# A change to a kernel

A Trainium2 kernel in raw Bass. Each change is traced through the code before it is run; then its result is given, and at the end why.

## The inputs

From the reference program:

~~~python
kernel_name = 'mk_adj_ffn_d1_adj_r2_e019e5'
_drawn_inputs = setup_inputs
def setup_inputs(seed: int=0):
    np.random.seed(seed)
    _w = jnp.asarray
    def _rec_inputs():
        import jax
        import jax.numpy as jnp
        _gk = jax.random.key(seed)
        x = -0.0005207 + 1.001 * jax.random.normal(jax.random.fold_in(_gk, 1), (8192, 128), jnp.float32)
        _a = jax.random.bernoulli(jax.random.fold_in(_gk, 2), 0.000488281, (8192, 8192))
        _a = jnp.logical_or(_a, jnp.swapaxes(_a, -1, -2))
        _a = jnp.logical_or(_a, jnp.eye(8192, dtype=bool))
        _af = _a.astype(jnp.float32)
        _af = _af * jax.random.uniform(jax.random.fold_in(_gk, 3), (8192, 8192), jnp.float32, 0.05, 1)
        adj = _af
        return (x, adj)
    x, adj = _rec_inputs()
    def _L0_gnn_setup():
        import jax, jax.numpy as jnp
        import numpy as np
        N = 4096
        F_IN = 128
        F_OUT = 128
        key = jax.random.key(seed)
        k1, k2, k3 = jax.random.split(key, 3)
        H = jax.random.normal(k1, (N, F_IN), dtype=jnp.float32)
        A_tilde = jax.random.uniform(k2, (N, N), dtype=jnp.float32)
        limit = np.sqrt(6.0 / (F_IN + F_OUT)).astype(np.float32)
        W = jax.random.uniform(k3, (F_IN, F_OUT), dtype=jnp.float32, minval=-limit, maxval=limit)
        return {'H': H, 'A_tilde': A_tilde, 'W': W}
    _L0_gnn_all = _L0_gnn_setup()
    _L0_gnn_in = {k: v for k, v in _L0_gnn_all.items() if k in ('W',)}
    del _L0_gnn_all
    def _L0_ffn_setup():
        import jax, jax.numpy as jnp
        import numpy as np
        B, K, D = (256, 16, 128)
        E = 32
        H = int(D * 0.25)
        key = jax.random.key(seed)
        ks = jax.random.split(key, 7)
        d_rs = D ** (-0.5)
        h_rs = H ** (-0.5)
        x = jax.random.normal(ks[0], (B, K, D), dtype=jnp.float32)
        router_w = jax.random.uniform(ks[1], (E, D), jnp.float32, -d_rs, d_rs)
        router_b = jax.random.uniform(ks[2], (E,), jnp.float32, -d_rs, d_rs)
        W1 = jax.random.uniform(ks[3], (E, D, H), jnp.float32, -h_rs, h_rs)
        b1 = jax.random.uniform(ks[4], (E, H), jnp.float32, -h_rs, h_rs)
        W2 = jax.random.uniform(ks[5], (E, H, D), jnp.float32, -d_rs, d_rs)
        b2 = jax.random.uniform(ks[6], (E, D), jnp.float32, -d_rs, d_rs)
        return {'x': x, 'router_w': router_w, 'router_b': router_b, 'W1': W1, 'b1': b1, 'W2': W2, 'b2': b2}
    _L0_ffn_all = _L0_ffn_setup()
    _L0_ffn_in = {k: v for k, v in _L0_ffn_all.items() if k in ('router_w', 'router_b', 'W1', 'b1', 'W2', 'b2')}
    del _L0_ffn_all
    return {'x': x, 'adj': adj, 'L0_gnn_W': _L0_gnn_in['W'], 'L0_ffn_router_w': _L0_ffn_in['router_w'], 'L0_ffn_router_b': _L0_ffn_in['router_b'], 'L0_ffn_W1': _L0_ffn_in['W1'], 'L0_ffn_b1': _L0_ffn_in['b1'], 'L0_ffn_W2': _L0_ffn_in['W2'], 'L0_ffn_b2': _L0_ffn_in['b2']}
def setup_inputs(seed=0):
    import zlib
    import numpy as np
    out = dict(_drawn_inputs(seed))
    spreads = {}
    factors = {'L0_ffn_b1': 4.286}
    for name, (base, spread) in spreads.items():
        noise = np.random.default_rng([zlib.crc32(name.encode()), seed]).standard_normal(out[name].shape)
        drawn = base * np.exp(spread * noise) if base else spread * noise
        out[name] = jnp.asarray(drawn.astype(out[name].dtype))
    for name, factor in factors.items():
        out[name] = (out[name] * factor).astype(out[name].dtype)
    return out
~~~

## The kernel

This version passes the check below.

~~~python
from contextlib import ExitStack
import concourse.bass as bass
from concourse import mybir
def gnn_ffn_kernel(nc, x, adj, gnn_w, router_w, router_b, w1, b1, w2, b2, out):
    F32, BF16 = mybir.dt.float32, mybir.dt.bfloat16
    ALU, ACT, AX = mybir.AluOpType, mybir.ActivationFunctionType, mybir.AxisListType
    N, D = x.shape
    E, _, HID = w1.shape
    P = 128
    SQ = 32
    A = B = P // SQ
    G = A * B
    ROWS = G * SQ
    STRIPS = N // ROWS
    TQ = 4
    QS = STRIPS // TQ
    HB = B // 2
    CW = HB * TQ * SQ
    KEEP = [4] * 4 + [3] * 7 + [2] * 5
    EC = P // HID
    SLICES = E // EC
    EPS = 1e-5
    BIG = 1e30
    RAW = 3
    SLOTS = 20
    SLOTS2 = 13
    BANKS1, BANKS2 = 5, 4
    ACT_GROUPS = 11
    LOOK = 10
    SLACK = 6
    LATE = 4
    def kept(s, t):
        return t <= s + KEEP[s]
    chunks1 = [(s, q, h) for s in range(STRIPS) for q in reversed(range(QS)) for h in range(2)]
    order2 = [s for s in reversed(range(STRIPS)) if not kept(s, STRIPS - 1)]
    chunks2 = [(s, q, h) for s in order2 for q in range(QS) if not kept(s, TQ * q + TQ - 1) for h in range(2)]
    chunks = chunks1 + chunks2
    def pieces_of(n):
        s, q, h = chunks[n]
        return [(s, t, h) for t in range(TQ * q, TQ * q + TQ) if kept(s, t) == (n < len(chunks1))]
    turned_order = [p for n in range(len(chunks)) for p in pieces_of(n)]
    landed = {p: i for i, p in enumerate(turned_order)}
    left = {s: [p for p in turned_order if p[0] == s and p[1] < s] for s in range(STRIPS)}
    column = {s: [(r, s, h) for r in range(s + 1) if kept(r, s) for h in range(2)] for s in range(STRIPS)}
    phase1 = [p for s in range(STRIPS) for p in left[s] + column[s]]
    phase2 = turned_order[len(phase1):]
    product = phase1 + phase2
    N1 = len(phase1)
    place = {p: i for i, p in enumerate(product)}
    def ends(part):
        found = {}
        for p in part:
            found[p[0]] = (found.get(p[0], (p,))[0], p)
        return found
    opens = {f for part in (phase1, phase2) for f, _ in ends(part).values()}
    done_1 = {s: place[l] + 1 for s, (_, l) in ends(phase1).items()}
    done_2 = {s: place[l] + 1 for s, (_, l) in ends(phase2).items()}
    closes = {l for part in (phase1, phase2) for _, l in ends(part).values()}
    before = {s: place[(left[s] + column[s])[max(0, len(left[s]) - LATE)]] for s in range(STRIPS)}
    slots = [("turned", k, len(product)) for k in range(SLOTS)]
    slots += [("g", s, before[s]) for s in range(0, STRIPS, 2)]
    slots += [("prod", s, done_1[s]) for s in range(0, STRIPS, 2)]
    slot_of, slot_free = {}, {}
    last = dict.fromkeys(slots, -1)
    reached = 0
    for i, p in enumerate(turned_order):
        while landed[product[reached]] < i:
            reached += 1
        free = [k for k in slots if place[p] < k[2] and (i < N1 or k[1] < SLOTS2)]
        k = min(free, key=lambda k: (0, k[2]) if last[k] < reached - SLACK else (1, last[k]))
        slot_of[p], slot_free[p] = k, last[k] + 1
        last[k] = place[p]
    saved_1 = {s: s + 1 for s in range(STRIPS)}
    saved_2 = {s: STRIPS + 1 + i for i, s in enumerate(order2)}
    save_at = {}
    for s in range(STRIPS):
        save_at.setdefault(max(t for t in range(STRIPS) if kept(s, t)) + 1, []).append(s)
    ffn = [s for s in range(STRIPS) if s not in order2] + order2
    start = [(len(phase2) - 1) * n // (STRIPS - 1) for n in range(STRIPS)]
    STEP = (0, 3, 5, 7, 9)
    for n, s in enumerate(ffn):
        assert s not in order2 or start[n] >= done_2[s] - 1 - N1
    steps_at = {}
    QUARTERS = 4
    for n in range(STRIPS):
        if 0 < n < STRIPS:
            steps_at.setdefault(start[n], []).append(("emit", n - 1))
        for k, d in enumerate(STEP[:4]):
            steps_at.setdefault(start[n] + d, []).append((("message", "flip", "route", "choose")[k], n))
        for c in range(QUARTERS):
            steps_at.setdefault(start[n] + STEP[4], []).append(("experts", n, c))
    end = len(phase2) - 1
    assert start[-1] == end and start[-2] + STEP[3] < end
    for i in [i for i in steps_at if i >= start[-2] + STEP[4]]:
        del steps_at[i]
    m, n = STRIPS - 2, STRIPS - 1
    steps_at[end] = [("message", n), ("experts", m, 0), ("experts", m, 1), ("flip", n), ("experts", m, 2),
                     ("route", n), ("experts", m, 3), ("choose", n), ("emit", m)]
    steps_at[end] += [("experts", n, c) for c in range(QUARTERS)] + [("emit", n)]
    steps_at[start[-2] + STEP[0]] = [("emit", m - 1), ("message", m)]
    TAIL = end + 1
    adj_v = adj.rearrange("(q g t r) c -> q t r g c", q=QS, g=G, t=TQ, r=SQ)
    x_v = x.rearrange("(q a b t r) f -> q t a r b f", q=QS, a=A, b=B, t=TQ, r=SQ)
    out_v = out.rearrange("(q a b t r) f -> q t a r b f", q=QS, a=A, b=B, t=TQ, r=SQ)
    ctx = ExitStack()
    with ctx:
        def sb(name, shape, dt=F32):
            return ctx.enter_context(nc.sbuf_tensor(name, shape, dt))
        def sem(name):
            return ctx.enter_context(nc.semaphore(name))
        raw = sb("raw", [P, RAW, G, CW])
        turned = sb("turned", [P, SLOTS, HB, ROWS])
        g = sb("g", [P, STRIPS, B, D])
        prod = sb("prod", [P, STRIPS, ROWS])
        rowscale = sb("rowscale", [P, STRIPS, B])
        root = sb("root", [P, B])
        part = sb("part", [P, 2, G, 2 * QS])
        part_q = sb("part_q", [P, G])
        ident = sb("ident", [P, P])
        quads = sb("quads", [P, A, SQ])
        eps = sb("eps", [P, 1])
        w_sb = sb("w_sb", [P, D])
        rw_nat = sb("rw_nat", [E, D])
        rw_t = sb("rw_t", [P, E])
        rb = sb("rb", [P, E])
        b1_nat = sb("b1_nat", [SLICES, P])
        b1_t = sb("b1_t", [P, SLICES])
        b2_sb = sb("b2_sb", [3 * E, D])
        b2_rest = sb("b2_rest", [3 * E, D])
        b2_part = sb("b2_part", [3 * E, 3, D], BF16)
        b2_sum = sb("b2_sum", [3 * E, D], BF16)
        off = sb("off", [E, E, HID], BF16)
        count = sb("count", [P, B, E])
        xs = sb("xs", [P, 2, B, D])
        stats = sb("stats", [P, B, 6])
        mv = sb("mv", [P, B, 2])
        rstd = sb("rstd", [P, 2, B])
        y_t1 = sb("y_t1", [P, B * P])
        best = sb("best", [P, B])
        first = sb("first", [P, B])
        def spare(k, at, size):
            return turned[:, SLOTS2 + k, :, :].rearrange("p b r -> p (b r)")[:, at:at + size]
        w1_sb = spare(0, 0, E * HID).rearrange("p (e h) -> p e h", e=E)
        w2_sb = spare(1, 0, SLICES * D).rearrange("p (c d) -> p c d", c=SLICES)
        hid = spare(2, 0, 2 * B * P).rearrange("p (k r) -> p k r", k=2)
        x1 = spare(3, 0, 2 * B * D).rearrange("p (k b d) -> p k b d", k=2, b=B)
        y_t = [y_t1[:, :], spare(4, 0, B * P)]
        y = spare(6, 0, B * D).rearrange("p (b d) -> p b d", b=B)
        hot_t = [spare(5, k * B * P // 2, B * P // 2).bitcast(BF16)[0:3 * E, :] for k in range(2)]
        logit, hit = (spare(4, B * P + k * B * E, B * E).rearrange("p (b e) -> p b e", b=B) for k in range(2))
        onehot = spare(5, B * P, 3 * B * E).rearrange("p (b k e) -> p b k e", b=B, k=3)
        def slot(p):
            kind, k, _ = slot_of[p]
            if kind == "turned":
                return turned[:, k, :, :]
            return prod[:, k:k + HB, :] if kind == "prod" else g[:, k:k + HB, :, :].rearrange("p k b d -> p k (b d)")
        banks = [ctx.enter_context(nc.psum_tensor(f"bank{i}", [P, 512], F32)) for i in range(8)]
        open_1, open_2 = banks[0:4] + banks[6:7], banks[0:4]
        pz = banks[4:6]
        po = banks[6]
        pm = banks[7]
        raw_in = [sem(f"raw_in{i}") for i in range(RAW)]
        raw_summed = sem("raw_summed")
        raw_by_act = sem("raw_by_act")
        piece_turned = sem("piece_turned")
        piece_used = sem("piece_used")
        prod_saved = sem("prod_saved")
        const_pool = sem("const_pool")
        const_dma = sem("const_dma")
        experts_in = sem("experts_in")
        const_turned = sem("const_turned")
        const_kept = sem("const_kept")
        x_in = [sem(f"x_in{i}") for i in range(2)]
        norm_var = sem("norm_var")
        norm_root = sem("norm_root")
        ln_ready = sem("ln_ready")
        ln_turned = sem("ln_turned")
        ln_t_kept = sem("ln_t_kept")
        xw_ready = sem("xw_ready")
        sums_part = sem("sums_part")
        sums_full = sem("sums_full")
        sums_root = sem("sums_root")
        g_ready = sem("g_ready")
        dve_chain = sem("dve_chain")
        b2_split = sem("b2_split")
        f_prod_turned = sem("f_prod_turned")
        f_msg = sem("f_msg")
        f_y = sem("f_y")
        f_y_turned = sem("f_y_turned")
        f_y_t = sem("f_y_t")
        f_logits = sem("f_logits")
        f_onehot = sem("f_onehot")
        f_hot_turned = sem("f_hot_turned")
        f_hot = sem("f_hot")
        f_z = sem("f_z")
        f_hid = sem("f_hid")
        f_o_part = sem("f_o_part")
        f_ffn_t = sem("f_ffn_t")
        f_out_turned = sem("f_out_turned")
        f_res = sem("f_res")
        stored = [sem(f"stored{i}") for i in range(2)]
        def as_read(bank):
            return bank[:, :].rearrange("p (a b r) -> p a b r", a=A, b=B)
        def by_share(v):
            return v.rearrange("p (b a r) -> p a b r", a=A, b=B)
        CONST_DMAS = 7
        CHUNK_IN = 16 * A
        block = ctx.enter_context(nc.Block())
        @block.sync
        def _(sp):
            for n, (s, q, h) in enumerate(chunks):
                if n >= RAW:
                    m = n - RAW
                    if pieces_of(m):
                        sp.wait_ge(piece_turned, landed[pieces_of(m)[-1]] + 1)
                    else:
                        sp.wait_ge(raw_summed, m + 1)
                    if m < len(chunks1):
                        sp.wait_ge(raw_by_act, ACT_GROUPS * (m + 1))
                for a in range(A):
                    col = (q * A + a) * 2 * CW + h * CW
                    sp.dma_start(raw[SQ * a:SQ * a + SQ, n % RAW, :, :],
                                 adj_v[s // TQ, s % TQ, :, :, col:col + CW]).then_inc(raw_in[n % RAW], 16)
        @block.gpsimd
        def _(pool):
            pool.memset(ident[:, :], 0.0).then_inc(const_pool, 1)
            pool.memset(quads[:, :, :], 0.0).then_inc(const_pool, 1)
            pool.memset(off[:, :, :], 0.0).then_inc(const_pool, 1)
            pool.memset(eps[:, :], EPS).then_inc(const_pool, 1)
            pool.wait_ge(const_pool, 4)
            pool.iota(count[:, :, :], pattern=[[0, B], [1, E]], base=-E, channel_multiplier=0,
                      allow_small_or_imprecise_dtypes=True).then_inc(const_pool, 1)
            pool.affine_select(out=ident[:, :], in_=ident[:, :], compare_op=ALU.not_equal, fill=1.0, base=0,
                               pattern=[[-1, P]], channel_multiplier=1).then_inc(const_pool, 1)
            pool.affine_select(out=off[:, :, :], in_=off[:, :, :], compare_op=ALU.is_equal, fill=-BIG, base=0,
                               pattern=[[1, E], [0, HID]], channel_multiplier=-1).then_inc(const_pool, 1)
            for a in range(A):
                pool.affine_select(out=quads[:, :, :], in_=quads[:, :, :], compare_op=ALU.not_equal, fill=1.0,
                                   base=-SQ * a, pattern=[[0, A], [-1, SQ]], channel_multiplier=1)\
                    .then_inc(const_pool, 1)
                pool.wait_ge(const_pool, 8 + a)
            def load_x(k, s):
                if 2 <= k < STRIPS + 2:
                    pool.wait_ge(ln_turned, k - 1)
                elif k >= 2:
                    pool.wait_ge(f_y, k - 1 - STRIPS)
                for a in range(A):
                    pool.dma_start(xs[SQ * a:SQ * a + SQ, k % 2, :, :], x_v[s // TQ, s % TQ, a])\
                        .then_inc(x_in[k % 2], 16)
            for s in range(STRIPS):
                load_x(s, s)
            load_x(STRIPS, ffn[0])
            pool.wait_ge(piece_used, N1)
            pool.dma_start(w1_sb, w1.rearrange("e d h -> d e h")).then_inc(experts_in, 16)
            pool.dma_start(w2_sb, w2.rearrange("(c e) h d -> (e h) c d", e=EC)).then_inc(experts_in, 16)
            for n in range(STRIPS):
                if n + 1 < STRIPS:
                    load_x(STRIPS + n + 1, ffn[n + 1])
                s = ffn[n]
                pool.wait_ge(f_res, n + 1)
                for a in range(A):
                    pool.dma_start(out_v[s // TQ, s % TQ, a], x1[SQ * a:SQ * a + SQ, n % 2, :, :])\
                        .then_inc(stored[n % 2], 16)
            for i in range(2):
                pool.wait_ge(stored[i], STRIPS // 2 * A * 16)
        @block.scalar
        def _(act):
            act.dma_start(w_sb[:, :], gnn_w).then_inc(const_dma, 16)
            act.dma_start(rw_nat[:, :], router_w).then_inc(const_dma, 16)
            act.dma_start(b1_nat[:, :], b1.rearrange("(c e) h -> c (e h)", e=EC)).then_inc(const_dma, 16)
            for k in range(3):
                act.dma_start(b2_sb[E * k:E * k + E, :], b2).then_inc(const_dma, 16)
            act.dma_start(rb[:, :], router_b.rearrange("(o e) -> o e", o=1).broadcast_to((P, E)))\
                .then_inc(const_dma, 16)
            act.wait_ge(const_turned, 1)
            nc.scalar.activation(rw_t[:, :], pm[:, 0:E], ACT.Copy)
            nc.scalar.activation(b1_t[:, :], pm[:, E:E + SLICES], ACT.Copy).then_inc(const_kept, 1)
            act.wait_ge(const_pool, 4)
            def norm_root_(k):
                act.wait_ge(norm_var, k + 1)
                if k >= 2:
                    act.wait_ge(ln_ready if k <= STRIPS else f_y,
                                k - 1 if k <= STRIPS else k - 1 - STRIPS)
                nc.scalar.activation(rstd[:, k % 2, :], mv[:, :, 1], ACT.Sqrt, bias=eps[:, 0:1])\
                    .then_inc(norm_root, 1)
            def turned_ln(s):
                act.wait_ge(ln_turned, s + 1)
                if s >= 1:
                    act.wait_ge(xw_ready, s)
                nc.scalar.activation(y_t[0], pz[0][:, :], ACT.Copy).then_inc(ln_t_kept, 1)
            def save(s):
                act.wait_ge(piece_used, done_1[s])
                nc.scalar.activation(by_share(prod[:, s, :]), as_read(open_1[s % BANKS1]), ACT.Copy).then_inc(prod_saved, 1)
            discard = [pm[:, i * CW:i * CW + CW] for i in range(2)]
            act.wait_ge(const_kept, 1)
            norm_root_(0)
            for n, (s, q, h) in enumerate(chunks1):
                act.wait_ge(raw_in[n % RAW], CHUNK_IN * (n // RAW + 1))
                if h == 0 and q == QS - 1 and s >= 2:
                    act.wait_ge(sums_part, s - 1)
                for i in range(ACT_GROUPS):
                    k = ACT_GROUPS * n + i
                    if k >= 2:
                        act.wait_ge(raw_by_act, k - 1)
                    nc.scalar.activation(discard[k % 2], raw[:, n % RAW, i, :], ACT.Copy,
                                         accum_out=part[:, s % 2, i, 2 * q + h:2 * q + h + 1])\
                        .then_inc(raw_by_act, 1)
                if h == 1 and q == QS - 1 and s + 1 < STRIPS:
                    norm_root_(s + 1)
                if h == 0 and q == 1:
                    turned_ln(s)
                    for r in save_at.get(s, []):
                        save(r)
                if h == 1 and q == 0:
                    act.wait_ge(sums_full, s + 1)
                    for a in range(A):
                        ins = nc.scalar.activation(root[SQ * a:SQ * a + SQ, :],
                                                   pz[0][SQ * a:SQ * a + SQ, B * a:B * a + B], ACT.Sqrt)
                    ins.then_inc(sums_root, 1)
            for r in save_at[STRIPS]:
                save(r)
            def message(n):
                s = ffn[n]
                act.wait_ge(f_prod_turned, n + 1)
                if n >= 2:
                    act.wait_ge(stored[n % 2], n // 2 * A * 16)
                for b in range(B):
                    ins = nc.scalar.activation(x1[:, n % 2, b, :], pm[:, b * D:b * D + D], ACT.Relu,
                                               scale=rowscale[:, s, b:b + 1])
                ins.then_inc(f_msg, 1)
                norm_root_(STRIPS + n)
            def flip(n):
                act.wait_ge(f_y_turned, n + 1)
                nc.scalar.activation(y_t[n % 2], pm[:, :], ACT.Copy).then_inc(f_y_t, 1)
            def choose(n):
                act.wait_ge(f_hot_turned, n + 1)
                nc.scalar.activation(hot_t[n % 2], pm[0:3 * E, :], ACT.Copy).then_inc(f_hot, 1)
            def experts(n, quarter):
                for c in range(2 * quarter, 2 * quarter + 2):
                    k = SLICES * n + c
                    act.wait_ge(f_z, k + 1)
                    if k >= 2:
                        act.wait_ge(f_o_part, k - 1)
                    nc.scalar.activation(hid[:, k % 2, :], pz[(c + 1) % 2][:, :], ACT.Relu, bias=b1_t[:, c:c + 1])\
                        .then_inc(f_hid, 1)
                if quarter == QUARTERS - 1:
                    act.wait_ge(f_o_part, SLICES * (n + 1))
                    nc.scalar.activation(prod[:, ffn[n], :], po[:, :], ACT.Relu).then_inc(f_ffn_t, 1)
            for i in range(TAIL):
                for what, *n in steps_at.get(i, []):
                    if what == "message":
                        message(*n)
                    elif what == "flip":
                        flip(*n)
                    elif what == "choose":
                        choose(*n)
                    elif what == "experts":
                        experts(*n)
        @block.vector
        def _(dve):
            links = [0]
            def chain(ins):
                links[0] += 1
                ins.then_inc(dve_chain, 1)
                dve.wait_ge(dve_chain, links[0])
            def layer_norm(k, src, dst, done):
                for b in range(B):
                    ins = nc.vector.bn_stats(stats[:, b, :], src[:, b, :])
                chain(ins)
                for b in range(B):
                    ins = nc.vector.bn_aggr(mv[:, b, :], stats[:, b, :])
                ins.then_inc(norm_var, 1)
                dve.wait_ge(norm_root, k + 1)
                chain(nc.vector.reciprocal(rstd[:, k % 2, :], rstd[:, k % 2, :]))
                for b in range(B):
                    ins = nc.vector.tensor_scalar(dst[:, b, :], src[:, b, :], mv[:, b, 0:1], rstd[:, k % 2, b:b + 1],
                                                  ALU.subtract, ALU.mult)
                ins.then_inc(done, 1)
            def norm_x(s):
                dve.wait_ge(x_in[s % 2], 64 * (s // 2 + 1))
                layer_norm(s, xs[:, s % 2, :, :], xs[:, s % 2, :, :], ln_ready)
            def turn(n):
                for p in pieces_of(n):
                    if slot_free[p] > 0:
                        dve.wait_ge(piece_used, slot_free[p])
                    src = raw[:, n % RAW, :, :].rearrange("p g (b t c) -> p g b t c", b=HB, t=TQ)
                    dst = slot(p).rearrange("p b (g r) -> p g b r", r=SQ)
                    nc.vector.transpose(dst, src[:, :, :, p[1] % TQ, :]).then_inc(piece_turned, 1)
            def finish_sums(s):
                dve.wait_ge(sums_root, s + 1)
                chain(nc.vector.reciprocal(rowscale[:, s, :], root[:, :]))
                dve.wait_ge(xw_ready, s + 1)
                nc.vector.tensor_tensor(g[:, s, :, :], pz[1][:, :].rearrange("p (b f) -> p b f", b=B),
                                        rowscale[:, s, :].unsqueeze(2).broadcast_to((P, B, D)),
                                        ALU.mult).then_inc(g_ready, 1)
            dve.wait_ge(const_dma, 16 * CONST_DMAS)
            chain(nc.vector.tensor_copy(b2_part[:, 0, :], b2_sb[:, :]))
            chain(nc.vector.tensor_tensor(b2_rest[:, :], b2_sb[:, :], b2_part[:, 0, :], ALU.subtract))
            chain(nc.vector.tensor_copy(b2_part[:, 1, :], b2_rest[:, :]))
            chain(nc.vector.tensor_tensor(b2_rest[:, :], b2_rest[:, :], b2_part[:, 1, :], ALU.subtract))
            chain(nc.vector.tensor_copy(b2_part[:, 2, :], b2_rest[:, :]))
            for k in range(3):
                ins = nc.vector.tensor_copy(b2_sum[E * k:E * k + E, :], b2_part[E * k:E * k + E, k, :])
            ins.then_inc(b2_split, 1)
            norm_x(0)
            for n, (s, q, h) in enumerate(chunks1):
                dve.wait_ge(raw_in[n % RAW], CHUNK_IN * (n // RAW + 1))
                nc.vector.tensor_reduce(part[:, s % 2, ACT_GROUPS:G, 2 * q + h], raw[:, n % RAW, ACT_GROUPS:G, :],
                                        AX.X, ALU.add).then_inc(raw_summed, 1)
                if h == 1 and q == 0:
                    dve.wait_ge(raw_summed, n + 1)
                    dve.wait_ge(raw_by_act, ACT_GROUPS * (n + 1))
                    if s >= 1:
                        dve.wait_ge(sums_full, s)
                    nc.vector.tensor_reduce(part_q[:, :], part[:, s % 2, :, :], AX.X, ALU.add)\
                        .then_inc(sums_part, 1)
                turn(n)
                if h == 1 and q == 0:
                    finish_sums(s)
                if h == 1 and q == QS - 1 and s + 1 < STRIPS:
                    norm_x(s + 1)
            def turn_chunk(n):
                dve.wait_ge(raw_in[n % RAW], CHUNK_IN * (n // RAW + 1))
                turn(n)
            def merge(s):
                dve.wait_ge(piece_used, done_2[s])
                dve.wait_ge(prod_saved, STRIPS)
                nc.vector.tensor_tensor(by_share(prod[:, s, :]), as_read(open_2[s % BANKS2]),
                                        by_share(prod[:, s, :]), ALU.add).then_inc(prod_saved, 1)
            def message(n):
                k = STRIPS + n
                dve.wait_ge(x_in[k % 2], 64 * (k // 2 + 1))
                dve.wait_ge(f_msg, n + 1)
                chain(nc.vector.tensor_tensor(x1[:, n % 2, :, :], xs[:, k % 2, :, :], x1[:, n % 2, :, :], ALU.add))
                if n >= 1:
                    dve.wait_ge(f_y_turned, n)
                layer_norm(k, x1[:, n % 2, :, :], y, f_y)
            def route(n):
                def wide(v):
                    return v.unsqueeze(2).broadcast_to((P, B, E))
                dve.wait_ge(f_logits, n + 1)
                chain(nc.vector.tensor_tensor(logit[:, :, :], pm[:, 0:B * E].rearrange("p (b e) -> p b e", b=B),
                                              rb[:, :].unsqueeze(1).broadcast_to((P, B, E)), ALU.add))
                chain(nc.vector.tensor_reduce(best[:, :], logit[:, :, :], AX.X, ALU.max))
                chain(nc.vector.tensor_tensor(hit[:, :, :], logit[:, :, :], wide(best[:, :]), ALU.is_equal))
                chain(nc.vector.tensor_tensor(hit[:, :, :], hit[:, :, :], count[:, :, :], ALU.mult))
                chain(nc.vector.tensor_reduce(first[:, :], hit[:, :, :], AX.X, ALU.min))
                if n >= 1:
                    dve.wait_ge(f_hot_turned, n)
                nc.vector.tensor_tensor(onehot, count[:, :, :].unsqueeze(2).broadcast_to((P, B, 3, E)),
                                        first[:, :].unsqueeze(2).unsqueeze(3).broadcast_to((P, B, 3, E)),
                                        ALU.is_equal)\
                    .then_inc(f_onehot, 1)
            def emit(n):
                dve.wait_ge(f_out_turned, n + 1)
                nc.vector.tensor_tensor(x1[:, n % 2, :, :], pz[0][:, :].rearrange("p (b f) -> p b f", b=B),
                                        x1[:, n % 2, :, :], ALU.add).then_inc(f_res, 1)
            todo = list(range(len(chunks1), len(chunks)))
            for i in range(TAIL):
                while todo and landed[pieces_of(todo[0])[-1]] - N1 < i + LOOK:
                    turn_chunk(todo.pop(0))
                if i < len(phase2) and phase2[i] in closes:
                    merge(phase2[i][0])
                for what, *n in steps_at.get(i, []):
                    if what == "message":
                        message(*n)
                    elif what == "route":
                        route(*n)
                    elif what == "emit":
                        emit(*n)
        @block.tensor
        def _(pe):
            pe.wait_ge(const_pool, 11)
            pe.wait_ge(const_dma, 16 * CONST_DMAS)
            nc.tensor.transpose(pm[:, 0:E], rw_nat[:, :], ident[0:E, 0:E])
            nc.tensor.transpose(pm[:, E:E + SLICES], b1_nat[:, :], ident[0:SLICES, 0:SLICES])\
                .then_inc(const_turned, 1)
            pe.wait_ge(const_kept, 1)
            def multiply(p):
                s, t, h = p
                pe.wait_ge(piece_turned, landed[p] + 1)
                if place[p] < N1:
                    bank = open_1[s % BANKS1]
                    if p in opens and s >= BANKS1:
                        pe.wait_ge(prod_saved, saved_1[s - BANKS1])
                else:
                    bank = open_2[s % BANKS2]
                    if p in opens:
                        earlier = [saved_2[r] for r in order2 if r % BANKS2 == s % BANKS2 and r > s]
                        pe.wait_ge(prod_saved, max(earlier, default=STRIPS))
                for b in range(HB):
                    ins = nc.tensor.matmul(bank[:, :], g[:, t, HB * h + b, :], slot(p)[:, b, :],
                                           start=(b == 0 and p in opens), stop=(b == HB - 1 and p in closes))
                ins.then_inc(piece_used, 1)
            def turn_ln(s):
                pe.wait_ge(ln_ready, s + 1)
                if s >= 1:
                    pe.wait_ge(sums_root, s)
                for b in range(B):
                    ins = nc.tensor.transpose(pz[0][:, b * P:b * P + P], xs[:, s % 2, b, :], ident[:, :])
                ins.then_inc(ln_turned, 1)
            def times_w(s):
                pe.wait_ge(ln_t_kept, s + 1)
                if s >= 1:
                    pe.wait_ge(g_ready, s)
                for b in range(B):
                    ins = nc.tensor.matmul(pz[1][:, b * D:b * D + D], y_t[0][:, b * P:b * P + P], w_sb[:, :],
                                           start=True, stop=True)
                ins.then_inc(xw_ready, 1)
            def sum_quads(s):
                pe.wait_ge(sums_part, s + 1)
                nc.tensor.matmul(pz[0][:, 0:G], quads[:, :, :], part_q[:, :], start=True, stop=True)\
                    .then_inc(sums_full, 1)
            turn_ln(0)
            for s in range(STRIPS):
                late = max(0, len(left[s]) - LATE)
                for p in left[s][:late]:
                    multiply(p)
                times_w(s)
                sum_quads(s)
                for p in left[s][late:]:
                    multiply(p)
                pe.wait_ge(g_ready, s + 1)
                for p in column[s]:
                    multiply(p)
                if s + 1 < STRIPS:
                    turn_ln(s + 1)
            def message(n):
                s = ffn[n]
                pe.wait_ge(prod_saved, saved_2.get(s, STRIPS))
                if n >= 1:
                    pe.wait_ge(f_hot, n)
                for b in range(B):
                    ins = nc.tensor.transpose(pm[:, b * D:b * D + D], prod[:, s, b * P:b * P + P], ident[:, :])
                ins.then_inc(f_prod_turned, 1)
            def flip(n):
                pe.wait_ge(f_y, n + 1)
                pe.wait_ge(f_msg, n + 1)
                for b in range(B):
                    ins = nc.tensor.transpose(pm[:, b * P:b * P + P], y[:, b, :], ident[:, :])
                ins.then_inc(f_y_turned, 1)
            def route(n):
                pe.wait_ge(f_y_t, n + 1)
                for b in range(B):
                    ins = nc.tensor.matmul(pm[:, b * E:b * E + E], y_t[n % 2][:, b * P:b * P + P], rw_t[:, :],
                                           start=True, stop=True)
                ins.then_inc(f_logits, 1)
            def choose(n):
                pe.wait_ge(f_onehot, n + 1)
                for b in range(B):
                    ins = nc.tensor.transpose(pm[0:3 * E, b * P:b * P + P], onehot[:, b, :, :], ident[:, :])
                ins.then_inc(f_hot_turned, 1)
            def experts(n, quarter):
                def hidden(c):
                    k = SLICES * n + c
                    if k == 0:
                        pe.wait_ge(experts_in, 32)
                    if c == 0:
                        pe.wait_ge(f_hot, n + 1)
                    if c == 1 and n >= 1:
                        pe.wait_ge(f_res, n)
                    if k >= 2:
                        pe.wait_ge(f_hid, k - 1)
                    bank = pz[(c + 1) % 2]
                    nc.tensor.matmul(bank[:, :], w1_sb[:, EC * c:EC * c + EC, :], y_t[n % 2],
                                     start=True, stop=False)
                    nc.tensor.matmul(bank[:, :], off[:, EC * c:EC * c + EC, :], hot_t[n % 2][0:E, :],
                                     start=False, stop=True).then_inc(f_z, 1)
                def output(c):
                    k = SLICES * n + c
                    if c == 0:
                        if n == 0:
                            pe.wait_ge(b2_split, 1)
                        else:
                            pe.wait_ge(f_ffn_t, n)
                        nc.tensor.matmul(po[:, :], b2_sum[:, :], hot_t[n % 2], start=True, stop=False)
                    pe.wait_ge(f_hid, k + 1)
                    nc.tensor.matmul(po[:, :], w2_sb[:, c, :], hid[:, k % 2, :], start=False,
                                     stop=(c == SLICES - 1)).then_inc(f_o_part, 1)
                for c in range(2 * quarter, 2 * quarter + 2):
                    hidden(c)
                    if c > 0:
                        output(c - 1)
                if quarter == QUARTERS - 1:
                    output(SLICES - 1)
            def emit(n):
                pe.wait_ge(f_ffn_t, n + 1)
                for b in range(B):
                    ins = nc.tensor.transpose(pz[0][:, b * P:b * P + P], prod[:, ffn[n], b * P:b * P + P], ident[:, :])
                ins.then_inc(f_out_turned, 1)
            for i in range(TAIL):
                if i < len(phase2):
                    multiply(phase2[i])
                for what, *n in steps_at.get(i, []):
                    {"message": message, "flip": flip, "route": route, "choose": choose,
                     "experts": experts, "emit": emit}[what](*n)
_INS = ["x", "adj", "L0_gnn_W", "L0_ffn_router_w", "L0_ffn_router_b", "L0_ffn_W1", "L0_ffn_b1", "L0_ffn_W2",
        "L0_ffn_b2"]
def kernel(**inputs):
    import numpy as np
    import concourse.bacc as bacc
    from concourse.bass_utils import run_bass_kernel_spmd
    nc = bacc.Bacc("TRN2", target_bir_lowering=False, num_devices=1)
    arrays, args = {}, []
    for name in _INS:
        a = np.ascontiguousarray(inputs[name])
        arrays[f"in_{name}"] = a
        args.append(nc.dram_tensor(f"in_{name}", a.shape, mybir.dt.from_np(a.dtype), kind="ExternalInput").ap())
    shape = arrays["in_x"].shape
    args.append(nc.dram_tensor("out_0", shape, mybir.dt.float32, kind="ExternalOutput").ap())
    gnn_ffn_kernel(nc, *args)
    r = run_bass_kernel_spmd(nc, [arrays], core_ids=[0])
    return r.results[0]["out_0"]
~~~

## The check

Each version is built for the chip and then run in the instruction-level simulator with its race detector on. The run must end, and the outputs must be finite and agree with the reference within bounds. A version can fail by a data race, a semaphore race, a deadlock, NaN or inf, wrong values, a read of memory that it has not written, or a refusal by the build. The simulator fills memory that was never written with NaN and refuses most reads of bytes that still belong to an earlier tile. The race detector takes semaphore waits and drains, with what follows from them, as order. Queue order serves between TensorE's matmuls and transposes, except in the row-tile case below; on another engine it does not order a compute instruction's write after an earlier compute instruction's read, whatever the distance. It also counts as data races, when nothing orders them, two engines on one PSUM bank and 32-partition quadrant, reads included; two matmuls from different row tiles of one tiling mode into one bank and quadrant; and two Pool instructions in which different Q7 cores both read or both write the same 16 partitions, the cores being counted from each operand's start partition. A wait on an engine's compute instruction covers its earlier compute instructions. Most reads of SBUF or PSUM bytes last written under another tensor's name are refused, padding included.

## Change 1, to the kernel above

~~~diff
--- before.py
+++ after.py
@@ -27,7 +27,7 @@
     BANKS1, BANKS2 = 5, 4
     ACT_GROUPS = 11
     LOOK = 10
-    SLACK = 6
+    SLACK = 2
     LATE = 4
     def kept(s, t):
         return t <= s + KEEP[s]
@@ -64,10 +64,10 @@
     last = dict.fromkeys(slots, -1)
     reached = 0
     for i, p in enumerate(turned_order):
-        while landed[product[reached]] < i:
+        while i < N1 and landed[product[reached]] < i and product[reached][1] < p[0]:
             reached += 1
         free = [k for k in slots if place[p] < k[2] and (i < N1 or k[1] < SLOTS2)]
-        k = min(free, key=lambda k: (0, k[2]) if last[k] < reached - SLACK else (1, last[k]))
+        k = min(free, key=lambda k: (0, k[2]) if i < N1 and last[k] < reached - SLACK else (1, last[k]))
         slot_of[p], slot_free[p] = k, last[k] + 1
         last[k] = place[p]
     saved_1 = {s: s + 1 for s in range(STRIPS)}
~~~

### Trace

1. Inventory.
 - Hunk 1: `SLACK` goes from 6 to 2.
 - Hunk 2a: `reached` now moves only for `i < N1`, over products whose t is below the strip being turned.
 - Hunk 2b: the class-0 choice needs `i < N1`; otherwise the smallest `last[k]` wins.
 - Touched: `slot_of` and `slot_free`, hence which part of `turned`, `g` or `prod` each transpose writes, and its value in `dve.wait_ge(piece_used, slot_free[p])`. No shape, bank or increment changes.

2. Is a slot ever overwritten before its reader is done? `slot_free[p] = last[k] + 1`, and `last[k]` is the place of the slot's latest occupant. `multiply` increments `piece_used` once per product, in PE order, and matmuls complete in order by the Trainium skill's TensorE page. Any choice by `min` therefore keeps the write after the read.

3. Aliased slots: `place[p] < k[2]` is untouched. For ("g", s), places below `before[s]` precede `times_w(s)`, and `finish_sums` waits `xw_ready` s+1 before writing g[s]. For ("prod", s), `save(s)` waits `piece_used >= done_1[s]`; `done_1` does not fall from s to s+1 (rows 3 and 4 both end in column 7). That closes the alias.

4. The remaining danger is deadlock: DVE waits on a product that needs a later DVE action. Column s needs `g_ready` s+1, issued by `finish_sums(s)` after all turns of strip s. The new `product[reached][1] < p[0]` stops `reached` before column[s], so class 0 never names such a product.

5. Late left pieces need `sum_quads(s)`, hence `sums_part`, issued in chunk (s,0,1) before `turn(n)`.
 - s >= 4: the last four of left[s] are (s,0..3,1), turned in that very chunk.
 - s=1: late=0, and in chunk (1,0,0) `reached` is at most L+1; class 0 needs last < L-1.
 - s=2: `reached` is L+2, last < L. Safe by exactly the slack of 2.
 - s=3: `reached` is L+3, so last may be L, yet late=2 puts L ahead of `times_w(3)`. Safe.

6. Opening waits: row 5 opens at (5,4,0) and needs `prod_saved` 1, from `save(0)` in ACT chunk (5,1,0). That chunk is already loaded, and column 4 is done. Row 8 needs rows up to 3, saved in the same chunk position; row 9 needs row 4, saved in strip 8; row 15 needs row 10, saved in strip 14. None waits on a later turn.

7. Can the choice fall to class 1 with an unreachable product? Pending pieces (r <= s, t >= s, two halves):
 - s=2: 24; s=3: 28; s=4: 28; s=5: 26; s=6: 24; s=7: 22; s=8 to 10: 20; s=11: 18; then falling.
 - Slots usable at s=4: 20 turned, g 6..14 (5), prod 2..14 (7) = 32, with g4 and prod0 for left pieces only. 28 pending plus two held by slack is 30.
 - s=3: at least 32 against 28+2. s=5: 32 against 26+2. s=6: 30. s=8: 28 against 20+2. s=10: 26. s=12: 24 against 16.
 Smallest deadline first fills g6 and prod2 with t=4,5 pieces, leaving later slots for t=7. Should a slack-held slot be picked, its last is still below `reached`, an executable product of column s-1. No unreachable pick appears.

8. Start: in strip 0 `reached` is 0, and -1 < -2 is false, so class 1 takes unused slots, `turned` 0..9 for the ten pieces. `slot_free` 0 skips the wait. In strip 1 `reached` is 2 and -1 < 0 admits unused slots.

9. Phase 2: the filter allows only `turned` 0..12 (every g or prod deadline is at most N1). The first 13 pieces take slots last used in phase 1, whose products need nothing from phase 2. Afterwards it is a rotation of 13: relative piece j waits for product j-13. `LOOK = 10` gives j <= i+9 at DVE step i, hence product i-4 at most, needing PE steps through i-5 while DVE has finished its steps through i-1. The former rule, with last < i-6, reused after 7 and waited up to product i+2. The new wait is looser, so no new cycle.

10. Expert scratch lives in `turned` 13 and up. The weight DMAs wait `piece_used >= N1`, and `x1`, `y` and `onehot` writes follow `f_prod_turned`, behind all phase-1 products on PE. Phase 2 pieces stay below 13. Did a looser DVE wait carry any other order? `merge` waits `done_2` and `prod_saved`; raw reuse rests on `piece_turned`; pm and pz accesses have their own semaphores.

11. Build: the loop cannot run `reached` past the list, since it stops at an unlanded product. The `start` assertions do not use slots, and `free` always contains a turned slot.

12. Forecast: a pass. The riskiest place is slot pressure in strips 3 and 4, closed by the count of 28 pending against 32 and by `product[reached][1] < p[0]`. Deadlock through a miscounted greedy choice is the residual risk.

Verdict before the run: it passes the check (chance of passing: 88 in 100).

### Result

The version passed the check.

## Why change 1 passed

A near version deadlocked:

~~~text
DeadlockException: Deadlock detected!
simulate(): machine quiescent with 6 timeline(s) still parked — deadlock:
  Core 0: DVE waits for PE, PE waits for DVE.
  Core 0: DVE is stuck at I-6519 (StreamTranspose, kernel.py:388): piece_used (Sem106) is 364 and must be >= 365. PE I-8827 (Matmult, kernel.py:492) would add 1, but comes 6 instructions after I-8820, where PE is stuck; 147 more instructions would add to it.
  Core 0: PE is stuck at I-8820 (EventSemaphore, just before kernel.py:540): f_y (Sem129) is 0 and must be >= 1. DVE I-6544 (TensorScalarPtr, kernel.py:376) would add 1, but comes 18 instructions after I-6519, where DVE is stuck; 15 more instructions would add to it.
[cut]
~~~

From that version to this one:

~~~diff
--- before.py
+++ after.py
@@ -65,8 +65,8 @@
     reached = 0
     for i, p in enumerate(turned_order):
-        while landed[product[reached]] < i and (i >= N1 or product[reached][1] < p[0]):
+        while i < N1 and landed[product[reached]] < i and product[reached][1] < p[0]:
             reached += 1
         free = [k for k in slots if place[p] < k[2] and (i < N1 or k[1] < SLOTS2)]
-        k = min(free, key=lambda k: (0, k[2]) if last[k] < reached - SLACK else (1, last[k]))
+        k = min(free, key=lambda k: (0, k[2]) if i < N1 and last[k] < reached - SLACK else (1, last[k]))
         slot_of[p], slot_free[p] = k, last[k] + 1
         last[k] = place[p]
~~~

Phase 2 could most easily have broken. TensorE steps wait on messages that VectorE produces only after its look-ahead turns, so no turn may wait for a product behind such a step. With class 0 now limited to `i < N1`, phase 2 always takes the smallest `last[k]` and rotates over `turned` 0 to 12. Piece j waits for product j-13. `LOOK = 10` gives j <= i+9, so step i asks at most for product i-4.

The near version kept class 0 in phase 2 with `SLACK = 2`, which permits reuse after three products, up to i+6. Its message fits: N1 recounts to 360, and `piece_used` 364 means phase-2 products 0 to 3 are done. TensorE then waits at `flip(0)`, in step 3, for `f_y` 1. VectorE is still in its turns of step 0, before `message(0)`, asking for 365, which is product 4.

In phase 1, `product[reached][1] < p[0]` keeps class 0 off column s, which needs `g_ready` from later on the same VectorE queue. Both versions have that guard there. The deciding rule comes from the code: each engine runs its own order, and a wait must not need an increment that lies behind itself. The kernel before the change reused at distance 7 or more, at most product i+2, short of that `flip`.

On a chip. No chip run of this version is shown, and a pass in the simulator leaves that open.

The trace in hindsight. Step 9 decided it: its distance of 13, its i-4, and i+2 for the former rule all recount. Step 5's margins hold for strips 1, 2 and 3, and step 7's pending counts (24, 28, 28, 26, 24, 22, 20, 18) and slot counts recount too. One sentence of step 7 is false as written: it says that a slack-held slot's last is an executable product of column s-1. Once `reached` has moved into left[s], the held products can be left pieces of strip s; in chunk (1,0,0) the held (1,0,0) sits behind `sum_quads(1)`, whose `sums_part` VectorE issues only in the next chunk, so picking that slot there would deadlock. The verdict does not fall with it, since the pass shows that no such pick blocked the run. Step 7 compares totals and does not run the greedy choice, whose deadlines restrict which piece fits which slot; the pass settles that doubt, which step 12 left open as "a miscounted greedy choice". Step 9 did not work out what `SLACK = 2` would do if class 0 stayed in phase 2.

To carry over. When a change alters which buffer slot is reused, compute per phase the newest product a refill can wait for, look-ahead included, and check that the consumer reaches it without needing anything the refilling engine issues later.
